# A change to a kernel

A Trainium2 kernel in raw Bass for eight cores. Each change is traced through the code before it is run; then its result is given, and at the end why.

## The inputs

From the reference program:

~~~python
kernel_name = 'mk_conv_seq_d4_conv_nchw16_3e5210'
~~~

The reference program's inputs, by name, type and shape, before any split over the cores:

~~~text
x: float32 [8, 16, 512, 512]
L0_conv_w1: float32 [16, 16, 3, 3]
L0_conv_b1: float32 [16]
L0_conv_w2: float32 [16, 16, 3, 3]
L0_conv_b2: float32 [16]
L1_conv_w1: float32 [16, 16, 3, 3]
L1_conv_b1: float32 [16]
L1_conv_w2: float32 [16, 16, 3, 3]
L1_conv_b2: float32 [16]
L2_conv_w1: float32 [16, 16, 3, 3]
L2_conv_b1: float32 [16]
L2_conv_w2: float32 [16, 16, 3, 3]
L2_conv_b2: float32 [16]
L3_conv_W1: float32 [1, 32]
L3_conv_b1: float32 [32]
L3_conv_W2: float32 [32, 16]
L3_conv_b2: float32 [16]
L3_conv_c: float32 []
L3_conv_L_multiplier: float32 []
L3_conv_init_L: float32 []
~~~

## The kernel

This version passes the check below.

~~~python
from contextlib import ExitStack
import numpy as np
import concourse.bass as bass
from concourse import mybir
ALU = mybir.AluOpType
ACT = mybir.ActivationFunctionType
F32 = mybir.dt.float32
CORES = 8
P = 128
IMAGES, CH, ROWS, COLS = 8, 16, 512, 512
Q = 32
HALF = 64
STEPS = 32
CONVS = 6
HIDDEN = 32
EPS = 1e-6
WIDTH = COLS + 2
PLANE = COLS // 2
TILES = 4
SHARED = (2, 4)
TURNED = (0, 0, 1, 1, 0, 0, 1)
NEAR = (3, 3, 3, 2, 3, 2)
FAR = (5, 3, 5, 2, 5, 2)
SUMS = 3
PAIR_SUMS = 2
NEAR_SUMS = {2: 2, 4: 2}
LATE = STEPS - 3
LAG = (2.5, 2.5, 2.5, 2.5, 2.5)
X_LAG = 1.3
def late(L, k):
    return L == 5 and k >= LATE
def order():
    done, ended, jobs, now = [0] * CONVS, {}, [], 0.0
    while len(jobs) < CONVS * STEPS:
        best = None
        for c in range(CONVS):
            k, L = done[c], c + 1
            if k == STEPS or (c and done[c - 1] <= min(k + 1, STEPS - 1)):
                continue
            if late(L, k):
                if done[1] < STEPS:
                    continue
            elif L < CONVS and (k >= done[L] + NEAR[L] or k >= done[L] + FAR[L]):
                continue
            if L < CONVS and L % 2 == 0 and k >= done[L + 1] + FAR[L]:
                continue
            if c == 0 and k >= done[1] + FAR[0]:
                continue
            ready = ended[c - 1, min(k + 1, STEPS - 1)] + LAG[c - 1] if c else X_LAG * k
            if best is None or (max(ready, now), -c) < best[:2]:
                best = (max(ready, now), -c, c, k)
        start, _, c, k = best
        now = start + (0.83 if c in SHARED else 1.0) + (0.33 if c == CONVS - 1 else 0.0)
        ended[c, k] = now
        done[c] += 1
        jobs.append((c, k))
    return jobs
JOBS = order()
TURN = {job: j for j, job in enumerate(JOBS)}
WHOLE = 25
def whole(L, k):
    return TURN[L - 1, k] < WHOLE
SHARED_TURNS = {job: n for n, job in enumerate(job for job in JOBS if job[0] in SHARED)}
WARMING = 4
REACH = 256 + 4 * (STEPS - 1) + 2
TABLE = REACH + COLS
SMALL = (("conv_bias", CONVS), ("w1", 1), ("b1", 1), ("out_bias", 1), ("scalars", 3))
LARGE = (("row_index", TILES * STEPS), ("w2", Q), ("distance", TABLE))
def parity(L, f):
    return (f + TURNED[L]) % 2
def seam(c, k, h, f):
    L, t = c + 1, parity(c + 1, f)
    if (h, f // 2) == (0, 0):
        first = 4 * k + 2 * t - 6 + L
        return first == -1 if L % 2 else first in (-2, 0)
    return L == CONVS and (h, f // 2, k, t) == (1, 1, STEPS - 1, 1)
def conv_kernel(nc, x, weights, small, large, out):
    with ExitStack() as ctx:
        def sb(name, shape, dt=F32):
            return ctx.enter_context(nc.sbuf_tensor(name, shape, dt))
        def sem(name):
            return ctx.enter_context(nc.semaphore(name))
        w_sb = [sb(f"w{c}", [P, 5 if c in SHARED else 3, 2, 2, Q]) for c in range(CONVS)]
        small_sb = sb("small_sb", [P, sum(n for _, n in SMALL)])
        large_sb = sb("large_sb", [P, sum(n for _, n in LARGE)])
        parts = {}
        for held, names in ((small_sb, SMALL), (large_sb, LARGE)):
            at = 0
            for name, n in names:
                parts[name] = held[:, at:at + n]
                at += n
        bias_sb, w1, b1, out_bias, scalars = (parts[n] for n, _ in SMALL)
        row_sb, w2, dist_sb = (parts[n] for n, _ in LARGE)
        nears = [sb(f"near{L}", [P, NEAR[L], 2, WIDTH]) for L in range(CONVS)]
        fars = [sb(f"far{L}", [P, FAR[L], 2, WIDTH]) for L in range(CONVS)]
        near_sums = {L: sb(f"near_sums{L}", [P, NEAR_SUMS[L], 2, PLANE]) for L in SHARED}
        far_sums = {L: sb(f"far_sums{L}", [P, PAIR_SUMS, 2, PLANE]) for L in SHARED}
        shared_sb = sb("shared_sb", [P, 2, 2, PLANE])
        hidden = sb("hidden", [P, 2, TILES, COLS])
        magnitude = sb("magnitude", [P, 4])
        final_bias = sb("final_bias", [P, 1])
        kept = [None] + [nc.dram_tensor(f"kept{L}", (2, Q, 2, WIDTH), F32, kind="Internal").ap() for L in range(1, CONVS)]
        ps = ctx.enter_context(nc.psum_tensor("ps", [P, 8, COLS], F32))
        small_in, large_in = sem("small_in"), sem("large_in")
        weights_in = [sem(f"weights_in{c}") for c in range(CONVS)]
        x_near_in = [sem(f"x_near_in{i}") for i in range(NEAR[0])]
        x_far_in = [sem(f"x_far_in{i}") for i in range(FAR[0])]
        zeros_made, padded = sem("zeros_made"), sem("padded")
        prep_v, prep_a = sem("prep_v"), sem("prep_a")
        final_bias_made = sem("final_bias_made")
        hidden_made, hidden_read = sem("hidden_made"), sem("hidden_read")
        conv_done = [sem(f"conv_done{c}") for c in range(CONVS)]
        near_made = [None] + [sem(f"near_made{L}") for L in range(1, CONVS + 1)]
        next_in = [None] + [[sem(f"next_in{L}_{i}") for i in range(FAR[L] + (3 if L == 5 else 0))] for L in range(1, CONVS)]
        weights_made = {c: sem(f"weights_made{c}") for c in SHARED}
        near_sums_made = {c: sem(f"near_sums_made{c}") for c in SHARED}
        far_sums_made = {c: sem(f"far_sums_made{c}") for c in SHARED}
        shared_done, shared_read = sem("shared_done"), sem("shared_read")
        added = {c: sem(f"added{c}") for c in SHARED}
        next_pool = [None] + [sem(f"next_pool{L}") for L in range(1, CONVS)]
        kept_in = [None] + [sem(f"kept_in{L}") for L in range(1, CONVS)]
        out_stored = [sem(f"out_stored{i}") for i in range(FAR[4])]
        block = ctx.enter_context(nc.Block())
        def half(h):
            return slice(HALF * h, HALF * (h + 1))
        def quad(q):
            return slice(Q * q, Q * (q + 1))
        def near(L, k):
            return nears[1][:, k - LATE, :, :] if late(L, k) else nears[L][:, k % NEAR[L], :, :]
        def far(L, k):
            return fars[1][:, k - LATE, :, :] if late(L, k) else fars[L][:, k % FAR[L], :, :]
        def sums(j):
            at = 2 * (j % SUMS)
            return ps[:, at:at + 2, :]
        def far_round(L, k):
            return (FAR[L] + k - LATE, 0) if late(L, k) else (k % FAR[L], k // FAR[L])
        def next_done(L, k):
            slot, round = far_round(L, k)
            return next_in[L][slot], 33 * round + 33
        def wait_slot(engine, L, k):
            if whole(L, k):
                slot, round = far_round(L, k)
                engine.wait_ge(next_in[L][slot], 33 * round + 32)
            else:
                wait_free(engine, L, k)
        def wait_near_free(engine, L, k):
            if late(L, k):
                engine.wait_ge(conv_done[1], STEPS)
            elif k >= NEAR[L]:
                engine.wait_ge(conv_done[L], k - NEAR[L] + 1)
        def wait_free(engine, L, k):
            if late(L, k):
                engine.wait_ge(conv_done[1], STEPS)
            elif k >= FAR[L]:
                engine.wait_ge(conv_done[L], k - FAR[L] + 1)
                if L % 2 == 0:
                    engine.wait_ge(near_made[L + 2], k - FAR[L] + 1)
                if L == 4:
                    engine.wait_ge(out_stored[k % FAR[4]], 16 * (k // FAR[4]))
        shared = ps[:, 2 * SUMS:2 * SUMS + 2, 0:PLANE]
        def by_parity(L, slot):
            if L in SHARED:
                return slot.rearrange("p s (o n) -> p s o n", o=2)[:, :, :, 0:PLANE]
            return slot[:, :, 1:COLS + 1].rearrange("p s (n o) -> p s o n", o=2)
        def sums_by_parity(j, c):
            if c in SHARED:
                return sums(j).rearrange("p s (o n) -> p s o n", o=2)
            return sums(j).rearrange("p s (n o) -> p s o n", o=2)
        @block.sync
        def _(sp):
            def load_near(k):
                sp.dma_start(near(0, k), x[k, 0]).then_inc(x_near_in[k % NEAR[0]], 16)
            def load_far(k):
                sp.dma_start(far(0, k), x[k, 1]).then_inc(x_far_in[k % FAR[0]], 16)
            def load_weights(c):
                sp.dma_start(w_sb[c][:, 0:3, :, :, :], weights[:, c]).then_inc(weights_in[c], 16)
            def complete_last(L):
                k = STEPS - 1
                wait_free(sp, L, k)
                sp.wait_ge(kept_in[L], 48 if L % 2 else 64)
                for i, q in enumerate((quad(TURNED[L]), quad(2 + TURNED[L]))):
                    sp.dma_start(far(L, k)[q, :, :], kept[L][i]).then_inc(next_in[L][far_round(L, k)[0]], 16)
            def hand_over(L, k):
                sp.wait_ge(near_made[L], k + 1)
                wait_free(sp, L, k)
                for q in (quad(1 - TURNED[L]), quad(3 - TURNED[L])):
                    sp.dma_start(far(L, k)[q, :, :], near(L, k)[q, :, :]).then_inc(next_in[L][far_round(L, k)[0]], 16)
            def keep(L):
                src, dst = near(L, 0), kept[L]
                low, high = quad(TURNED[L]), quad(2 + TURNED[L])
                sp.wait_ge(near_made[L], 1)
                if L % 2 == 0:
                    for i, (q, other) in enumerate(((low, high), (high, low))):
                        sp.dma_start(dst[i, :, 0, :], src[q, 1, :]).then_inc(kept_in[L], 16)
                        sp.dma_start(dst[i, :, 1, :], src[other, 0, :]).then_inc(kept_in[L], 16)
                else:
                    sp.dma_start(dst[0], src[high, :, :]).then_inc(kept_in[L], 16)
                    sp.dma_start(dst[1, :, 0, :], src[low, 1, :]).then_inc(kept_in[L], 16)
                    sp.dma_start(dst[1, :, 1, :], src[low, 0, :]).then_inc(kept_in[L], 16)
            for k in range(3):
                if k < NEAR[0]:
                    load_near(k)
                load_far(k)
            load_weights(1)
            load_far(3)
            sp.wait_ge(padded, 1)
            for c, k in JOBS:
                L = c + 1
                if c == 0 and k + NEAR[0] < STEPS:
                    sp.wait_ge(conv_done[0], k + 1)
                    if 0 in SHARED:
                        sp.wait_ge(near_sums_made[0], k + 1)
                    load_near(k + NEAR[0])
                if c == 0 and k == 0:
                    for slot in range(4, FAR[0]):
                        load_far(slot)
                elif c == 0 and k < 3:
                    load_weights(k + 1)
                elif c == 1 and k == 1:
                    sp.dma_start(large_sb[:, :], large).then_inc(large_in, 16)
                elif c == 1 and 2 <= k < 4:
                    load_weights(k + 2)
                if L < CONVS and k == 0:
                    keep(L)
                if c == 1 and k + FAR[0] < STEPS:
                    sp.wait_ge(conv_done[0], k + 1)
                    sp.wait_ge(near_made[2], k + 1)
                    if 0 in SHARED:
                        sp.wait_ge(far_sums_made[0], k + 1)
                    load_far(k + FAR[0])
                if L < CONVS and k == STEPS - 1:
                    complete_last(L)
                if L < CONVS and k < STEPS - 1 and not whole(L, k):
                    hand_over(L, k)
                if L == CONVS and k < STEPS - 1:
                    sp.wait_ge(near_made[L], k + 1)
                    sp.dma_start(out[k], far(4, k)).then_inc(out_stored[k % FAR[4]], 16)
                elif L == CONVS:
                    for strip in range(2):
                        sp.wait_ge(near_made[L], k + 1 + strip)
                        sp.dma_start(out[k, :, strip, :], far(4, k)[:, strip, :]).then_inc(out_stored[k % FAR[4]], 16)
            for i in range(FAR[4]):
                last = 16 if i == (STEPS - 1) % FAR[4] else 0
                sp.wait_ge(out_stored[i], 16 * ((STEPS - 1 - i) // FAR[4] + 1) + last)
        @block.tensor
        def _(pe):
            def position(k, to):
                pe.wait_ge(hidden_made, k + 1)
                for f in range(TILES):
                    for h in range(2):
                        mm = pe.matmul(to[quad(f), h, :], w2[half(h), :], hidden[half(h), k % 2, f, :],
                                       start=True, stop=False)
                mm.then_inc(hidden_read, 1)
            def wait_near(c, k):
                if c == 0:
                    pe.wait_ge(x_near_in[k % NEAR[0]], 16 * (k // NEAR[0] + 1))
                else:
                    pe.wait_ge(near_made[c], k + 1)
            def wait_far(c, k):
                if c == 0:
                    pe.wait_ge(x_far_in[k % FAR[0]], 16 * (k // FAR[0] + 1))
                else:
                    pe.wait_ge(*next_done(c, k))
                    if k < STEPS - 1:
                        pe.wait_ge(next_pool[c], k + 1)
            def wait_banks(j, c, k):
                if j >= SUMS:
                    before, at = JOBS[j - SUMS]
                    if before in SHARED:
                        pe.wait_ge(added[before], at + 1)
                    else:
                        pe.wait_ge(near_made[before + 1], at + 1)
                if c in SHARED and SHARED_TURNS[c, k] > 0:
                    pe.wait_ge(shared_read, SHARED_TURNS[c, k])
            def columns(c):
                if c not in SHARED:
                    return [(i, i, 0, COLS, i == 0, i == 2) for i in range(3)]
                return [(0, PLANE, 0, PLANE, True, False), (3, PLANE + 1, 0, PLANE, False, True), None,
                        (4, 0, PLANE, PLANE, True, False), (2, 1, PLANE, PLANE, False, True)]
            def conv(j, c, k):
                to, L = sums(j), c + 1
                if k == 0:
                    pe.wait_ge(weights_in[c], 16)
                    if c in SHARED:
                        pe.wait_ge(weights_made[c], 1)
                wait_banks(j, c, k)
                if L == CONVS:
                    position(k, to)
                for n, step in enumerate(columns(c)):
                    for t in range(2):
                        if n == 0:
                            (wait_far if t else wait_near)(c, k)
                        if step is None:
                            pe.wait_ge(far_sums_made[c] if t else near_sums_made[c], k + 1)
                            src = far_sums[c][:, k % PAIR_SUMS, :, :] if t else near_sums[c][:, k % NEAR_SUMS[c], :, :]
                            i, first, at, count, start, stop = 1, 0, 0, PLANE, True, True
                        else:
                            src = far(c, k) if t else near(c, k)
                            i, first, at, count, start, stop = step
                        for f in range(TILES):
                            if parity(L, f) != t:
                                continue
                            for h in range(2):
                                end = 1 if seam(c, k, h, f) else 0
                                tile = shared[quad(f), h, :] if step is None else to[quad(f), h, at:at + count]
                                mm = pe.matmul(tile, w_sb[c][half(h), i, t, end, :],
                                               src[half(h), f // 2, first:first + count],
                                               start=start and L < CONVS, stop=stop)
                    if step is None:
                        mm.then_inc(shared_done, 1)
                mm.then_inc(conv_done[c], 1)
            pe.wait_ge(zeros_made, 1)
            for _ in range(WARMING):
                for f in range(TILES):
                    for h in range(2):
                        pe.matmul(ps[quad(f), 6 + h, :], hidden[half(h), 0, 0, 0:Q], hidden[half(h), 0, 0, :], start=True, stop=True)
            pe.wait_ge(padded, 1)
            for j, (c, k) in enumerate(JOBS):
                conv(j, c, k)
        @block.gpsimd
        def _(pool):
            def pair_sums(L, src, to):
                both = by_parity(L, src)
                return nc.gpsimd.tensor_tensor(to, both[:, :, 0, :], both[:, :, 1, :], ALU.add)
            def input_sums(k):
                if k >= NEAR_SUMS[0]:
                    pool.wait_ge(conv_done[0], k - NEAR_SUMS[0] + 1)
                pool.wait_ge(x_near_in[k % NEAR[0]], 16 * (k // NEAR[0] + 1))
                pair_sums(0, near(0, k), near_sums[0][:, k % NEAR_SUMS[0], :, :]).then_inc(near_sums_made[0], 1)
                if k >= PAIR_SUMS:
                    pool.wait_ge(conv_done[0], k - PAIR_SUMS + 1)
                pool.wait_ge(x_far_in[k % FAR[0]], 16 * (k // FAR[0] + 1))
                pair_sums(0, far(0, k), far_sums[0][:, k % PAIR_SUMS, :, :]).then_inc(far_sums_made[0], 1)
            def hand_on(L, k):
                wait_slot(pool, L, k)
                pool.wait_ge(near_made[L], k + 2)
                q = quad(2 + TURNED[L])
                nc.gpsimd.tensor_copy(out=far(L, k)[q, :, :], in_=near(L, k + 1)[q, :, :]).then_inc(
                    next_pool[L], 1)
            def first_sums(L, k):
                pool.wait_ge(near_made[L], k + 1)
                if k >= NEAR_SUMS[L]:
                    pool.wait_ge(conv_done[L], k - NEAR_SUMS[L] + 1)
                pair_sums(L, near(L, k), near_sums[L][:, k % NEAR_SUMS[L], :, :]).then_inc(near_sums_made[L], 1)
            def second_sums(L, k):
                pool.wait_ge(*next_done(L, k))
                if k >= PAIR_SUMS:
                    pool.wait_ge(conv_done[L], k - PAIR_SUMS + 1)
                pair_sums(L, far(L, k), far_sums[L][:, k % PAIR_SUMS, :, :]).then_inc(far_sums_made[L], 1)
            for L in range(CONVS):
                at = slice(PLANE, WIDTH, PLANE + 1) if L in SHARED else slice(0, WIDTH, WIDTH - 1)
                if L > 0:
                    nc.gpsimd.memset(nears[L][:, :, :, at], 0.0)
                    last = nc.gpsimd.memset(fars[L][:, :, :, at], 0.0)
            last.then_inc(padded, 1)
            pool.wait_ge(padded, 1)
            before = padded, 1
            if 0 in SHARED:
                input_sums(0)
                before = far_sums_made[0], 1
            for c, k in JOBS:
                L = c + 1
                if c == 0 and 0 in SHARED and k + 1 < STEPS:
                    pool.wait_ge(*before)
                    input_sums(k + 1)
                    before = far_sums_made[0], k + 2
                if L in SHARED and k > 0:
                    pool.wait_ge(*before)
                    first_sums(L, k - 1)
                    before = near_sums_made[L], k
                if L < CONVS and k > 0:
                    pool.wait_ge(*before)
                    hand_on(L, k - 1)
                    before = next_pool[L], k
                if L in SHARED and k > 0:
                    pool.wait_ge(*before)
                    second_sums(L, k - 1)
                    before = far_sums_made[L], k
                if L in SHARED and k == STEPS - 1:
                    first_sums(L, k)
                    second_sums(L, k)
                    before = far_sums_made[L], k + 1
        @block.scalar
        def _(act):
            def prepare():
                act.wait_ge(prep_v, 5)
                nc.scalar.activation(dist_sb, dist_sb, ACT.Ln, bias=1.0).then_inc(prep_a, 1)
                nc.scalar.activation(row_sb, row_sb, ACT.Ln, bias=1.0).then_inc(prep_a, 1)
            def hidden_rows(k):
                if k < 2:
                    act.wait_ge(prep_v, 8)
                    act.wait_ge(prep_a, 2)
                else:
                    act.wait_ge(hidden_read, k - 1)
                for f in range(TILES):
                    row = 256 * (f // 2) + 4 * k + 2 * parity(CONVS, f)
                    width = COLS if k < 2 else min(COLS, row + P + 2)
                    at, which = REACH - row, f * STEPS + k
                    made = nc.scalar.activation(hidden[:, k % 2, f, 0:width], dist_sb[:, at:at + width], ACT.Relu,
                                                bias=b1, scale=row_sb[:, which:which + 1])
                made.then_inc(hidden_made, 1)
            def read_shared(c, k):
                n = SHARED_TURNS[c, k]
                act.wait_ge(shared_done, n + 1)
                if n >= 2:
                    before, at = list(SHARED_TURNS)[n - 2]
                    act.wait_ge(added[before], at + 1)
                nc.scalar.activation(shared_sb[:, n % 2, :, :], shared, ACT.Identity,
                                     bias=bias_sb[:, c:c + 1]).then_inc(shared_read, 1)
            def relu_level(j, c, k):
                L = c + 1
                to = near(L, k)[:, :, 1:COLS + 1]
                if c in SHARED:
                    read_shared(c, k)
                    act.wait_ge(added[c], k + 1)
                    nc.scalar.activation(to, to, ACT.Relu).then_inc(near_made[L], 1)
                else:
                    act.wait_ge(conv_done[c], k + 1)
                    wait_near_free(act, L, k)
                    if k == NEAR[L]:
                        act.wait_ge(kept_in[L], 48)
                    nc.scalar.activation(to, sums(j), ACT.Relu, bias=bias_sb[:, c:c + 1]).then_inc(near_made[L], 1)
                if k > 0:
                    hand_on(L, k - 1)
                if k == STEPS - 1:
                    wait_free(act, L, k)
                    act.wait_ge(near_made[L], k + 1)
                    for q in (quad(1 - TURNED[L]), quad(3 - TURNED[L])):
                        made = nc.scalar.activation(far(L, k)[q, :, :], near(L, k)[q, :, :], ACT.Copy)
                    made.then_inc(next_in[L][far_round(L, k)[0]], 1)
                elif whole(L, k):
                    wait_free(act, L, k)
                    act.wait_ge(near_made[L], k + 1)
                    nc.scalar.activation(far(L, k), near(L, k), ACT.Copy).then_inc(next_in[L][far_round(L, k)[0]], 32)
            def hand_on(L, k):
                wait_slot(act, L, k)
                act.wait_ge(near_made[L], k + 2)
                q = quad(TURNED[L])
                nc.scalar.activation(far(L, k)[q, :, :], near(L, k + 1)[q, :, :], ACT.Copy).then_inc(
                    next_in[L][far_round(L, k)[0]], 1)
            act.dma_start(w_sb[0][:, 0:3, :, :, :], weights[:, 0]).then_inc(weights_in[0], 16)
            act.dma_start(small_sb[:, :], small).then_inc(small_in, 16)
            act.wait_ge(zeros_made, 1)
            nc.scalar.activation(magnitude[:, 3:4], hidden[:, 0, 0, 0:1], ACT.Ln, bias=1.0)
            act.wait_ge(small_in, 16)
            act.wait_ge(padded, 1)
            for j, (c, k) in enumerate(JOBS):
                if c % 2 == 0:
                    relu_level(j, c, k)
                if (c, k) == (3, 1):
                    prepare()
                if (c, k) == (4, 1):
                    hidden_rows(0)
                    hidden_rows(1)
                if c == 5 and k + 2 < STEPS:
                    hidden_rows(k + 2)
        @block.vector
        def _(dve):
            def prepare():
                dve.wait_ge(large_in, 16)
                product, abs_c, threshold = magnitude[:, 0:1], magnitude[:, 1:2], magnitude[:, 2:3]
                nc.vector.tensor_tensor(product, scalars[:, 1:2], scalars[:, 2:3], ALU.mult).then_inc(prep_v, 1)
                nc.vector.scalar_tensor_tensor(out=abs_c, in0=scalars[:, 0:1], scalar=-1.0, in1=scalars[:, 0:1],
                                               op0=ALU.mult, op1=ALU.max).then_inc(prep_v, 1)
                dve.wait_ge(prep_v, 2)
                nc.vector.scalar_tensor_tensor(out=threshold, in0=product, scalar=-1.0, in1=product,
                                               op0=ALU.mult, op1=ALU.max).then_inc(prep_v, 1)
                nc.vector.tensor_scalar(dist_sb, dist_sb, abs_c, None, ALU.mult).then_inc(prep_v, 1)
                dve.wait_ge(prep_v, 3)
                nc.vector.tensor_scalar(row_sb, row_sb, threshold, abs_c, ALU.max, ALU.mult).then_inc(prep_v, 1)
            def prepare_rows():
                dve.wait_ge(prep_a, 2)
                nc.vector.tensor_scalar(row_sb, row_sb, EPS, None, ALU.add).then_inc(prep_v, 1)
                dve.wait_ge(prep_v, 6)
                nc.vector.reciprocal(row_sb, row_sb).then_inc(prep_v, 1)
                dve.wait_ge(prep_v, 7)
                nc.vector.tensor_scalar(row_sb, row_sb, w1, None, ALU.mult).then_inc(prep_v, 1)
            def weight_sums(c):
                dve.wait_ge(weights_in[c], 16)
                a_b_c = w_sb[c].rearrange("p i t e n -> p i (t e n)")
                nc.vector.tensor_tensor(a_b_c[:, 3, :], a_b_c[:, 2, :], a_b_c[:, 1, :], ALU.subtract)
                nc.vector.tensor_tensor(a_b_c[:, 4, :], a_b_c[:, 0, :], a_b_c[:, 1, :],
                                        ALU.subtract).then_inc(weights_made[c], 1)
            def add_shared(j, c, k):
                L = c + 1
                dve.wait_ge(conv_done[c], k + 1)
                wait_near_free(dve, L, k)
                if k == NEAR[L]:
                    dve.wait_ge(kept_in[L], 48)
                dve.wait_ge(shared_read, SHARED_TURNS[c, k] + 1)
                both = shared_sb[:, SHARED_TURNS[c, k] % 2, :, :].unsqueeze(2).broadcast_to((P, 2, 2, PLANE))
                nc.vector.tensor_tensor(by_parity(L, near(L, k)), sums_by_parity(j, c), both,
                                        ALU.add).then_inc(added[c], 1)
            def residual_level(j, c, k):
                L = c + 1
                dve.wait_ge(conv_done[c], k + 1)
                if L == 2:
                    dve.wait_ge(x_far_in[k % FAR[0]], 16 * (k // FAR[0] + 1))
                else:
                    dve.wait_ge(*next_done(L - 2, k))
                    if k < STEPS - 1:
                        dve.wait_ge(next_pool[L - 2], k + 1)
                if L < CONVS:
                    wait_near_free(dve, L, k)
                    if k == NEAR[L]:
                        dve.wait_ge(kept_in[L], 64)
                else:
                    dve.wait_ge(conv_done[4], k + 1)
                old = by_parity(L - 2, far(L - 2, k))
                to = old if L == CONVS else by_parity(L, near(L, k))
                bias = final_bias[:, 0:1] if L == CONVS else bias_sb[:, c:c + 1]
                for strip in range(2):
                    part = nc.vector.scalar_tensor_tensor(
                        out=to[:, strip, :, :], in0=sums_by_parity(j, c)[:, strip, :, :], scalar=bias,
                        in1=old[:, strip, :, :], op0=ALU.add, op1=ALU.add)
                    if strip or (L == CONVS and k == STEPS - 1):
                        part.then_inc(near_made[L], 1)
                if L == CONVS:
                    return
                if k > 0:
                    hand_on(L, k - 1)
                if k == STEPS - 1:
                    wait_free(dve, L, k)
                    dve.wait_ge(near_made[L], k + 1)
                    for q in (quad(1 - TURNED[L]), quad(3 - TURNED[L])):
                        made = nc.vector.tensor_copy(out=far(L, k)[q, :, :], in_=near(L, k)[q, :, :])
                    made.then_inc(next_in[L][far_round(L, k)[0]], 1)
                elif whole(L, k):
                    wait_free(dve, L, k)
                    dve.wait_ge(near_made[L], k + 1)
                    nc.vector.tensor_copy(out=far(L, k), in_=near(L, k)).then_inc(next_in[L][far_round(L, k)[0]], 32)
            def hand_on(L, k):
                wait_slot(dve, L, k)
                dve.wait_ge(near_made[L], k + 2)
                q = quad(TURNED[L])
                nc.vector.tensor_copy(out=far(L, k)[q, :, :], in_=near(L, k + 1)[q, :, :]).then_inc(
                    next_in[L][far_round(L, k)[0]], 1)
            nc.vector.memset(hidden[:, 0, 0, :], 0.0).then_inc(zeros_made, 1)
            if 0 in SHARED:
                weight_sums(0)
            dve.wait_ge(small_in, 16)
            nc.vector.tensor_tensor(final_bias[:, :], bias_sb[:, 5:6], out_bias, ALU.add).then_inc(final_bias_made, 1)
            dve.wait_ge(padded, 1)
            dve.wait_ge(final_bias_made, 1)
            for j, (c, k) in enumerate(JOBS):
                if c % 2:
                    residual_level(j, c, k)
                elif c in SHARED:
                    add_shared(j, c, k)
                if (c, k) == (2, 2):
                    prepare()
                if (c, k) == (4, 0):
                    prepare_rows()
                if k == 0 and c + 1 in SHARED:
                    weight_sums(c + 1)
def tiles_of(w, c):
    w = np.transpose(w, (2, 3, 1, 0))
    L = c + 1
    pairs = np.zeros((2, 2, CH, 2, 2, 3, 2, CH), w.dtype)
    for shift in range(3):
        for pair, row_in, row_out, dy in ((0, 0, 0, 0), (0, 1, 0, 1), (0, 1, 1, 0),
                                          (1, 0, 0, 2), (1, 0, 1, 1), (1, 1, 1, 2)):
            pairs[pair, row_in, :, :, :, shift, row_out, :] = w[dy, shift][:, None, None, :]
    if L % 2:
        pairs[0, 1, :, :, 1, :, 1, :] = 0
        pairs[1, 0, :, :, 1, :, 0, :] = 0
    else:
        begins = (3 - L // 2) % 2
        pairs[0, 0, :, begins, 1, :, 0, :] = 0
        pairs[1, 1, :, 1 - begins, 1, :, 1, :] = 0
    quads = np.empty_like(pairs)
    for t in range(2):
        for pair in range(2):
            quads[(t + pair + TURNED[c]) % 2, :, :, t] = pairs[pair, :, :, t]
    return np.tile(quads.reshape(HALF, 2, 2, 3, Q).transpose(0, 3, 1, 2, 4), (2, 1, 1, 1, 1))
def kernel(**inputs):
    import concourse.bacc as bacc
    from concourse.bass_utils import run_bass_kernel_spmd
    a = {k: np.asarray(v) for k, v in inputs.items()}
    f32 = np.float32
    def placed(L):
        return np.arange(COLS) % 2 * (PLANE + 1) + np.arange(COLS) // 2 if L in SHARED else np.arange(COLS) + 1
    def tiled(v):
        def pairs(first):
            return np.roll(v, -first, 1).reshape(CH, 2, 2, STEPS, 2, 2, COLS).transpose(3, 1, 4, 5, 0, 2, 6)
        near = pairs(-6)
        far = np.array(near)
        far[:, :, 0] = pairs(-2)[:, :, 0]
        tiles = np.zeros((STEPS, 2, P, 2, WIDTH), v.dtype)
        for i, level in enumerate((near, far)):
            tiles[:, i, :, :, placed(0)] = level.reshape(STEPS, P, 2, COLS).transpose(3, 0, 1, 2)
        return tiles
    convs = [(a[f"L{n}_conv_w{i}"], a[f"L{n}_conv_b{i}"]) for n in range(3) for i in (1, 2)]
    w2 = np.zeros((2, 2, HIDDEN, 2, CH), f32)
    for e in range(2):
        w2[:, e, :, e, :] = a["L3_conv_W2"]
    group = P * np.arange(2)[:, None] + np.arange(2)
    distance = np.maximum(REACH + group.reshape(4, 1) - np.arange(TABLE), 0)
    f, k = np.arange(TILES)[:, None], np.arange(STEPS)
    rows = (256 * (f // 2) + 4 * k + 2 * parity(CONVS, f)).reshape(1, -1) + group.reshape(4, 1)
    constants = {
        "conv_bias": np.stack([np.tile(b, 8) for _, b in convs], 1),
        "w1": np.tile(a["L3_conv_W1"].reshape(HIDDEN), 4),
        "b1": np.tile(a["L3_conv_b1"], 4),
        "out_bias": np.tile(a["L3_conv_b2"], 8),
        "scalars": np.tile(np.stack([a["L3_conv_c"], a["L3_conv_L_multiplier"], a["L3_conv_init_L"]]), P),
        "row_index": np.repeat(rows.astype(f32), Q, 0),
        "w2": w2,
        "distance": np.repeat(distance.astype(f32), Q, 0),
    }
    shared = {
        "weights": np.stack([tiles_of(w, c) for c, (w, _) in enumerate(convs)], 1),
        "small": np.concatenate([constants[n].reshape(P, -1) for n, _ in SMALL], 1),
        "large": np.concatenate([constants[n].reshape(P, -1) for n, _ in LARGE], 1),
    }
    shared = {name: np.ascontiguousarray(v) for name, v in shared.items()}
    in_maps = [{"x": tiled(a["x"][n]), **shared} for n in range(CORES)]
    nc = bacc.Bacc("TRN2", target_bir_lowering=False, num_devices=1)
    aps = {name: nc.dram_tensor(name, v.shape, mybir.dt.from_np(v.dtype), kind="ExternalInput").ap()
           for name, v in in_maps[0].items()}
    out = nc.dram_tensor("out", (STEPS, P, 2, WIDTH), F32, kind="ExternalOutput").ap()
    conv_kernel(nc, out=out, **aps)
    results = run_bass_kernel_spmd(nc, in_maps, core_ids=list(range(CORES))).results
    images = [np.asarray(r["out"])[:, :, :, placed(4)].reshape(STEPS, 2, 2, 2, CH, 2, COLS)[:, :, ::-1 if TURNED[CONVS] else 1]
              .transpose(4, 1, 5, 0, 2, 3, 6).reshape(CH, ROWS, COLS) for r in results]
    return np.stack(images)
~~~

## The check

Each version is built for the chip and then run in the instruction-level simulator with its race detector on. The run must end, and the outputs must be finite and agree with the reference within bounds. A version can fail by a data race, a semaphore race, a deadlock, NaN or inf, wrong values, a read of memory that it has not written, or a refusal by the build. The simulator fills memory that was never written with NaN and refuses most reads of bytes that still belong to an earlier tile. The race detector takes semaphore waits and drains, with what follows from them, as order. Queue order serves between TensorE's matmuls and transposes, except in the row-tile case below; on another engine it does not order a compute instruction's write after an earlier compute instruction's read, whatever the distance. It also counts as data races, when nothing orders them, two engines on one PSUM bank and 32-partition quadrant, reads included; two matmuls from different row tiles of one tiling mode into one bank and quadrant; and two Pool instructions in which different Q7 cores both read or both write the same 16 partitions, the cores being counted from each operand's start partition. A wait on an engine's compute instruction covers its earlier compute instructions. Most reads of SBUF or PSUM bytes last written under another tensor's name are refused, padding included.

## Change 1, to the kernel above

~~~diff
--- before.py
+++ after.py
@@ -143,6 +143,8 @@
                 engine.wait_ge(next_in[L][slot], 33 * round + 32)
             else:
                 wait_free(engine, L, k)
+        def strips_of(L):
+            return 2 if L == CONVS else 1
         def wait_near_free(engine, L, k):
             if late(L, k):
                 engine.wait_ge(conv_done[1], STEPS)
@@ -154,9 +156,9 @@
             elif k >= FAR[L]:
                 engine.wait_ge(conv_done[L], k - FAR[L] + 1)
                 if L % 2 == 0:
-                    engine.wait_ge(near_made[L + 2], k - FAR[L] + 1)
+                    engine.wait_ge(near_made[L + 2], (k - FAR[L] + 1) * strips_of(L + 2))
                 if L == 4:
-                    engine.wait_ge(out_stored[k % FAR[4]], 16 * (k // FAR[4]))
+                    engine.wait_ge(out_stored[k % FAR[4]], 32 * (k // FAR[4]))
         shared = ps[:, 2 * SUMS:2 * SUMS + 2, 0:PLANE]
         def by_parity(L, slot):
             if L in SHARED:
@@ -232,16 +234,12 @@
                     complete_last(L)
                 if L < CONVS and k < STEPS - 1 and not whole(L, k):
                     hand_over(L, k)
-                if L == CONVS and k < STEPS - 1:
-                    sp.wait_ge(near_made[L], k + 1)
-                    sp.dma_start(out[k], far(4, k)).then_inc(out_stored[k % FAR[4]], 16)
-                elif L == CONVS:
+                if L == CONVS:
                     for strip in range(2):
-                        sp.wait_ge(near_made[L], k + 1 + strip)
+                        sp.wait_ge(near_made[L], 2 * k + 1 + strip)
                         sp.dma_start(out[k, :, strip, :], far(4, k)[:, strip, :]).then_inc(out_stored[k % FAR[4]], 16)
             for i in range(FAR[4]):
-                last = 16 if i == (STEPS - 1) % FAR[4] else 0
-                sp.wait_ge(out_stored[i], 16 * ((STEPS - 1 - i) // FAR[4] + 1) + last)
+                sp.wait_ge(out_stored[i], 32 * ((STEPS - 1 - i) // FAR[4] + 1))
         @block.tensor
         def _(pe):
             def position(k, to):
@@ -269,7 +267,7 @@
                     if before in SHARED:
                         pe.wait_ge(added[before], at + 1)
                     else:
-                        pe.wait_ge(near_made[before + 1], at + 1)
+                        pe.wait_ge(near_made[before + 1], (at + 1) * strips_of(before + 1))
                 if c in SHARED and SHARED_TURNS[c, k] > 0:
                     pe.wait_ge(shared_read, SHARED_TURNS[c, k])
             def columns(c):
@@ -513,7 +511,7 @@
                     part = nc.vector.scalar_tensor_tensor(
                         out=to[:, strip, :, :], in0=sums_by_parity(j, c)[:, strip, :, :], scalar=bias,
                         in1=old[:, strip, :, :], op0=ALU.add, op1=ALU.add)
-                    if strip or (L == CONVS and k == STEPS - 1):
+                    if strip or L == CONVS:
                         part.then_inc(near_made[L], 1)
                 if L == CONVS:
                     return
~~~

### Trace

1. The hunks in order.
 - `strips_of(L)` is new: 2 for L = 6, else 1.
 - `wait_free`: the `near_made[L + 2]` threshold is multiplied by `strips_of(L + 2)`, and the `out_stored` threshold goes from 16 to 32 per round.
 - sync: every step k now stores level 6 as two strip DMAs, waiting for `2 * k + 1 + strip`. The final waits become `32 * (...)`.
 - tensor, `wait_banks`: the threshold is multiplied by `strips_of(before + 1)`.
 - vector, `residual_level`: for L = 6 both strips increment `near_made[6]` at every k.
 - No buffer, bank or shape changes.

2. Count of `near_made[6]`. The two `scalar_tensor_tensor` instructions of step k increment under `if strip or L == CONVS`. After k = 0 the value is 2, after k = 15 it is 32, after k = 31 it is 64. For L = 2 and 4 only strip 1 increments, so those still count one per step. Levels 1, 3 and 5 come from ScalarE with one increment each. That matches `strips_of`.

3. Is any reader of `near_made[6]` left on the old scale? The waits on `near_made` are these.
 - `hand_over`, `keep` and every `hand_on` run for L < 6.
 - `first_sums` runs for L in (2, 4).
 - `wait_near` in the tensor block uses `near_made[c]` with c at most 5.
 - `load_far` waits on `near_made[2]`.
 - The waits inside `relu_level` and `residual_level` come after the L = 6 `return` or belong to other levels.
 
 Level 6 is reached only in `wait_free(…, 4, k)`, in `wait_banks` with `before` = 5, and in the store. All three were rescaled, so no stale threshold exists.

4. PSUM reuse. Job j uses banks 2*(j%3) and the next one. If job j-3 is (5, at), TensorE waits for `(at + 1) * 2`: 2 for at = 0, 32 for at = 15, 64 for at = 31. That value is the strip-1 increment, and a wait on it covers strip 0. With the old factor TensorE could have entered strip 1's bank while VectorE was reading it; the factor 2 rules that out. For `before` = 1 or 3 the factor is 1, matching step 2.

5. Slot reuse in `fars[4]`, FAR[4] = 5. For k = 5 `wait_free` asks `near_made[6]` ≥ (5-5+1)*2 = 2, both strips of step 0. For k = 17 it asks 26, both strips of step 12. For k = 31 it asks 54, step 26 complete. For L = 2 it asks `near_made[4]` ≥ (k-2) times 1, as that level counts.

6. `out_stored`. Each step adds 16 for strip 0 and 16 for strip 1, so 32 per use of a slot. At k = 5 slot 0 has been used once and the wait is 32*1. At k = 17 slot 2 has served steps 2, 7 and 12, which is 96, and the wait is 32*3 = 96. At k = 31 slot 1 has served 1, 6, 11, 16, 21 and 26, which is 192, and the wait is 32*6 = 192. Final waits: slot 0 serves 0 to 30 in seven uses, 32*(31//5+1) = 224; slot 1 serves 1 to 31 in seven, 224; slots 2 to 4 serve six, and for i = 4, 27//5+1 = 6 gives 192. None exceeds what arrives, so the kernel tail does not hang.

7. Two DMAs in flight share one semaphore. The Trainium skill, under why a DMA increments by 16, warns that early engine completions of a later DMA can fill the count of an earlier one. Is any wait placed at the half, 16? No: every threshold is a multiple of 32, which is the whole sum issued so far on that slot. Could the stores of step k add to it before a waiter at 32*(k//5) has passed?
 - The stores of k follow `near_made[6]` for k.
 - VectorE increments that only after `dve.wait_ge(*next_done(L - 2, k))` and, for k < 31, `next_pool[4]` ≥ k+1.
 - GpSimd's `wait_slot` stands before its `next_pool` increment, VectorE's own wait is earlier on its queue, and sync's `hand_over(4, k)` or `complete_last(4)` wait is earlier on sync's queue.
 
 All waiters are therefore ordered ahead of the next increments, and the wait can be met in one way only.

8. Semaphore order of the strip waits. Sync waits 2k+1, then 2k+2: 1 and 2 at k = 0, 31 and 32 at k = 15, 63 and 64 at k = 31. Both increments come from VectorE, whose queue is strict FIFO, so value 2k+1 always means strip 0 of step k. No other engine increments this semaphore.

9. The earlier strip-0 store is the new overlap. It reads `far(4, k)[:, 0, :]`, while VectorE may still be writing `to[:, 1, :, :]`, with `to = old = by_parity(4, far(4, k))`. Strip 0 covers bytes 0 to 2055 of the slot and strip 1 bytes 2056 to 4111, so they are disjoint. TensorE's and GpSimd's accesses to `far(4, k)` are over: `dve.wait_ge(conv_done[4], k + 1)` precedes both strips, and that convolution waited for `far_sums_made[4]`. Padding columns 256 and 513 of strip 0 arrive by the copies named in step 7 or by the memset, all before VectorE's first strip. The write of `out[k, :, 0, :]` does not overlap `out[k, :, 1, :]`.

10. Later writers that fill the slot again: sync `hand_over` and `complete_last`, GpSimd `hand_on`, VectorE `hand_on` and last copies. Each calls `wait_free`, directly or through `wait_slot`, or follows a whole-slot copy that did. The 32-per-round value covers both strip stores.

11. Deadlock. Sync's order of jobs is unchanged. Strip 0's wait is weaker than the previous whole-step wait, and strip 1's is equal to it, so no new dependency edge appears. Slot reuse at (4, k) still needs job (5, k-5), which `order` places earlier through `k >= done[L + 1] + FAR[L]`.

12. Legality and values. The strip DMA `[128, 514]` fp32 SBUF to DRAM on the sync queue is an ordinary copy with contiguous 2056-byte rows. Both SBUF and PSUM operands of the vector instruction are unchanged. `strips_of` is defined in the enclosing scope before any block runs. Every byte of `out` is still stored, from the same values.

13. Weighing. No fault was found. The riskiest access is the strip-0 store running beside VectorE's strip-1 write, together with the later reuse of that slot. It is closed by `sp.wait_ge(near_made[L], 2 * k + 1 + strip)` and by `engine.wait_ge(out_stored[k % FAR[4]], 32 * (k // FAR[4]))`. The forecast is that the version runs to its end and agrees with the reference.

Verdict before the run: it passes the check (chance of passing: 96 in 100).

### Result

The version passed the check.

## Why change 1 passed

A near version failed with a data race:

~~~text
PsumBankConflict: PSUM bank conflict (core 0): PE WRITE(ps) and the earlier DVE READ(ps) both use PSUM bank 5, partitions 32-63, and nothing orders them: the earlier instruction is DVE instruction #71 and engine PE is only synchronized with DVE instructions through #70.
[cut]
~~~

From that version to this one:

~~~diff
--- before.py
+++ after.py
@@ -144,4 +144,6 @@
             else:
                 wait_free(engine, L, k)
+        def strips_of(L):
+            return 2 if L == CONVS else 1
         def wait_near_free(engine, L, k):
             if late(L, k):
@@ -155,5 +157,5 @@
                 engine.wait_ge(conv_done[L], k - FAR[L] + 1)
                 if L % 2 == 0:
-                    engine.wait_ge(near_made[L + 2], k - FAR[L] + 1)
+                    engine.wait_ge(near_made[L + 2], (k - FAR[L] + 1) * strips_of(L + 2))
                 if L == 4:
                     engine.wait_ge(out_stored[k % FAR[4]], 32 * (k // FAR[4]))
@@ -266,5 +268,5 @@
                         pe.wait_ge(added[before], at + 1)
                     else:
-                        pe.wait_ge(near_made[before + 1], at + 1)
+                        pe.wait_ge(near_made[before + 1], (at + 1) * strips_of(before + 1))
                 if c in SHARED and SHARED_TURNS[c, k] > 0:
                     pe.wait_ge(shared_read, SHARED_TURNS[c, k])
~~~

The risky place is the PSUM bank reuse in `wait_banks`. Job j writes `sums(j)`, banks 2*(j%3) and the next, which job j-3 used. VectorE drains level 6 with two instructions, one strip and one bank each. Under `if strip or L == CONVS`, both now increment `near_made[6]`, so step `at` is finished only at 2*at+2. `(at + 1) * strips_of(before + 1)` asks for exactly that value, and strip 1's increment covers strip 0.

The near version counted the same way but kept `at + 1`. For at = 0 that is met by strip 0 alone, and for a larger `at` by a still earlier step. The message fits: PE is ordered through DVE #70 but not #71, and bank 5 is the second bank of a job with j%3 = 2, the one strip 1 reads. The job is likely (5, 0), which the message does not name. The rule, from the stated check and the PSUM page, is that two engines on one bank and quadrant need an order, reads included.

Before the change, `at + 1` sufficed because only strip 1 incremented for k < 31. The second reader of the count, `wait_free` for L = 4, got the same factor: k = 5 asks for 2, k = 31 for 54. No run shows that wait failing alone.

On a chip. No chip run of this version is shown, and a pass in the simulator leaves that open.

The trace in hindsight. The forecast was right. Step 4 decided it: it ties the factor 2 to strip 1's bank, which is the near version's conflict. Two statements are false, neither affecting the verdict. Step 4: "64 for at = 31"; (5, 31) is the last job, so no later job waits on it and `wait_banks` never asks for 64. Step 5: "`near_made[4]` ≥ (k-2)"; FAR[2] is 5, so the threshold is k-4. The pass settles, for the simulator, the scaled waits, the `out_stored` thresholds of 32 per round and the early strip-0 store. No step rested on left-out lines.

To carry over. When a change makes one step increment a semaphore once per strip instead of once, find every wait on that semaphore, PSUM bank reuse included, and check that its threshold names the increment of the last strip that the waiter needs: the last strip's for a whole step, strip 0's for a store of strip 0 alone.
